# Finer-grained loading of x for the first projection, and the placement of the layer-2 ReLU while the closing pipeline drains

A Trainium2 kernel in raw Bass, reviewed for correctness before it was run.

## The reference

~~~python
import numpy as np
import jax
import jax.numpy as jnp
def _softmax(x, axis=-1):
    return jax.nn.softmax(x, axis=axis)
def _gelu(x):
    return jax.nn.gelu(x, approximate=True)
def _silu(x):
    return jax.nn.silu(x)
def _sigmoid(x):
    return jax.nn.sigmoid(x)
def _layernorm(x, axis=-1, eps=1e-05):
    m = jnp.mean(x, axis=axis, keepdims=True)
    v = jnp.var(x, axis=axis, keepdims=True)
    return (x - m) / jnp.sqrt(v + eps)
def _scatter_add(tgt, idx, src, axis=0):
    return tgt.at[idx].add(src)
def _segment_sum(src, seg, n):
    return jax.ops.segment_sum(src, seg, n)
kernel_name = 'mk_adj_resnorm_d1_adj_r2_3fdbcf'
def setup_inputs(seed: int=0):
    np.random.seed(seed)
    _w = jnp.asarray
    def _rec_inputs():
        import jax
        import jax.numpy as jnp
        _gk = jax.random.key(seed)
        x = -0.000929 + 1 * jax.random.normal(jax.random.fold_in(_gk, 1), (8192, 128), jnp.float32)
        _a = jax.random.bernoulli(jax.random.fold_in(_gk, 2), 0.000976562, (8192, 8192))
        _a = jnp.logical_or(_a, jnp.eye(8192, dtype=bool))
        _af = _a.astype(jnp.float32)
        _af = _af * jax.random.uniform(jax.random.fold_in(_gk, 3), (8192, 8192), jnp.float32, 0.05, 1)
        adj = _af
        return (x, adj)
    x, adj = _rec_inputs()
    def _L0_gnn_setup():
        import jax, jax.numpy as jnp
        import numpy as np
        N = 4096
        D = 128
        key = jax.random.key(seed)
        kx, ka, kw1, kw2 = jax.random.split(key, 4)
        x = jax.random.normal(kx, (N, D), dtype=jnp.float32)
        A = jax.random.uniform(ka, (N, N), dtype=jnp.float32)
        s = 0.05
        W1 = jax.random.normal(kw1, (D, D), dtype=jnp.float32) * s
        b1 = jnp.zeros((D,), dtype=jnp.float32)
        W2 = jax.random.normal(kw2, (D, D), dtype=jnp.float32) * s
        b2 = jnp.zeros((D,), dtype=jnp.float32)
        return {'x': x, 'A': A, 'W1': W1, 'b1': b1, 'W2': W2, 'b2': b2}
    _L0_gnn_all = _L0_gnn_setup()
    _L0_gnn_in = {k: v for k, v in _L0_gnn_all.items() if k in ('W1', 'b1', 'W2', 'b2')}
    del _L0_gnn_all
    return {'x': x, 'adj': adj, 'L0_gnn_W1': _L0_gnn_in['W1'], 'L0_gnn_b1': _L0_gnn_in['b1'], 'L0_gnn_W2': _L0_gnn_in['W2'], 'L0_gnn_b2': _L0_gnn_in['b2']}
def reference(x, adj, L0_gnn_W1, L0_gnn_b1, L0_gnn_W2, L0_gnn_b2):
    import jax
    import jax.numpy as jnp
    def _L0_gnn_ref(x, A, W1, b1, W2, b2):
        import jax, jax.numpy as jnp
        import numpy as np
        N = 4096
        D = 128
        h = jax.nn.relu(jnp.matmul(A, jnp.matmul(x, W1)) + b1)
        h = jax.nn.relu(jnp.matmul(A, jnp.matmul(h, W2)) + b2)
        return h
    x = _layernorm(x + _L0_gnn_ref(x, adj, L0_gnn_W1, L0_gnn_b1, L0_gnn_W2, L0_gnn_b2), axis=-1)
    return x
_drawn_inputs = setup_inputs
def setup_inputs(seed=0):
    import zlib
    import numpy as np
    out = dict(_drawn_inputs(seed))
    spreads = {'L0_gnn_b1': (0.0, 0.1), 'L0_gnn_b2': (0.0, 0.1)}
    factors = {}
    for name, (base, spread) in spreads.items():
        noise = np.random.default_rng([zlib.crc32(name.encode()), seed]).standard_normal(out[name].shape)
        drawn = base * np.exp(spread * noise) if base else spread * noise
        out[name] = jnp.asarray(drawn.astype(out[name].dtype))
    for name, factor in factors.items():
        out[name] = (out[name] * factor).astype(out[name].dtype)
    return out
~~~

## The kernel before

This version passed the check below.

~~~python
from contextlib import ExitStack
import concourse.bass as bass
from concourse import mybir
ALU = mybir.AluOpType
ACT = mybir.ActivationFunctionType
F32 = mybir.dt.float32
F32R = mybir.dt.float32r
P = 128
D = 128
BLOCK = 512
TILES = BLOCK // P
HALF = 2
CHUNKS = TILES // HALF
RING = 4
GROUP = 2
X_GROUP = 4
LAGS = 6
EPS = 1e-5
LAYER1, FUSED, AGAIN = "layer1", "fused", "again"
def row_plan(phase, blocks):
    known = GROUP * phase
    single = [(LAYER1, None, kb) for kb in range(known, blocks)]
    again = [(AGAIN, q, kb) for q in range(phase) for kb in range(known - GROUP, known)]
    fused = [(FUSED, None, kb) for kb in range(known)]
    begin = single[:-2][:2]
    light = begin + again + single[len(begin):-2]
    plan, used = [], 0
    for n, block in enumerate(light):
        plan.append(block)
        while used < len(fused) * (n + 1) // len(light):
            plan.append(fused[used])
            used += 1
    return plan + single[-2:]
class Row:
    def __init__(self, phase, blocks):
        self.phase, self.start = phase, GROUP * phase
        self.chunks = [(kind, q, kb, half) for kind, q, kb in row_plan(phase, blocks) for half in range(CHUNKS)]
        self.first, self.last = {}, {}
        for n, (kind, q, _, _) in enumerate(self.chunks):
            sums = {LAYER1: ["one"], FUSED: ["one", "two"], AGAIN: [q]}[kind]
            for s in sums:
                self.first.setdefault(s, n)
                self.last[s] = n
        self.leaving = sorted((s for s in self.last if s != "one"), key=lambda s: self.last[s])
        assert all(self.last[s] + RING < len(self.chunks) for s in self.leaving)
        assert len(self.chunks) % RING == 0
    def leaving_before(self, n):
        return [s for s in self.leaving if self.last[s] + RING == n]
    def row_of(self, q, r):
        return r + (GROUP * q - self.start)
def gnn_kernel(nc, a_t, x_t, w1, b1, w2, b2, ident, out):
    blocks = x_t.shape[1] // BLOCK
    phases = blocks // GROUP
    rows = [Row(p, blocks) for p in range(phases)]
    per_row = [len(r.chunks) for r in rows]
    in_dram = blocks * CHUNKS
    begins = [GROUP * sum(per_row[:p]) for p in range(phases + 1)]
    leaves = [GROUP * sum(len(r.leaving) for r in rows[:p]) for p in range(phases + 1)]
    closing = [(kb, half) for kb in range(blocks - GROUP, blocks) for half in range(CHUNKS)]
    assert len(closing) == RING and blocks % 2 == 0
    with ExitStack() as ctx:
        def sb(name, shape, dt=F32):
            return ctx.enter_context(nc.sbuf_tensor(name, shape, dt))
        def psum(name, shape):
            return ctx.enter_context(nc.psum_tensor(name, shape, F32))
        def sem(name):
            return ctx.enter_context(nc.semaphore(name))
        y_hi = sb("y_hi", [P, blocks, BLOCK], F32R)
        y_lo = sb("y_lo", [P, blocks, BLOCK], F32R)
        z_hi = sb("z_hi", [P, blocks, BLOCK], F32R)
        z_lo = sb("z_lo", [P, blocks, BLOCK], F32R)
        a_raw = sb("a_raw", [P, RING, HALF * BLOCK])
        a_hi = sb("a_hi", [P, RING, HALF * BLOCK], F32R)
        a_lo = sb("a_lo", [P, RING, HALF * BLOCK], F32R)
        side = sb("side", [P, blocks, BLOCK])
        row_t = sb("row_t", [P, 2, BLOCK])
        x_again = sb("x_again", [P, 2, BLOCK])
        result = sb("result", [P, 2, BLOCK])
        w1_sb = sb("w1_sb", [P, D])
        w2_sb = sb("w2_sb", [P, D])
        id_sb = sb("id_sb", [P, P])
        bias = sb("bias", [P, 2])
        stats = sb("stats", [P, TILES, 6])
        mean_var = sb("mean_var", [P, TILES, 2])
        eps = sb("eps", [P, 1])
        deviation = sb("deviation", [P, TILES])
        guess = sb("guess", [P, TILES])
        newton = sb("newton", [P, TILES])
        inverse = sb("inverse", [P, TILES])
        shift = sb("shift", [P, TILES])
        one = psum("one", [P, 2, BLOCK])
        two = psum("two", [P, BLOCK])
        again = psum("again", [P, 2, BLOCK])
        small = psum("small", [P, 2, BLOCK])
        w1_in, weights_in, eps_set = sem("w1_in"), sem("weights_in"), sem("eps_set")
        x_in = [sem(f"x_in{g}") for g in range(blocks // X_GROUP)]
        a_in = [sem(f"a_in{s}") for s in range(RING)]
        a_hi_made = sem("a_hi_made")
        a_lo_made = sem("a_lo_made")
        a_used = sem("a_used")
        y_summed, y_hi_made, y_lo_made = sem("y_summed"), sem("y_hi_made"), sem("y_lo_made")
        h1_made = sem("h1_made")
        z_summed, z_hi_made, z_lo_made = sem("z_summed"), sem("z_hi_made"), sem("z_lo_made")
        two_left = sem("two_left")
        h2_summed, h2_made = sem("h2_summed"), sem("h2_made")
        x_again_in = [sem(f"x_again_in{s}") for s in range(2)]
        residual_made, turned, measured = sem("residual_made"), sem("turned"), sem("measured")
        variance_made, rooted, inverted = sem("variance_made"), sem("rooted"), sem("inverted")
        shift_made, result_made = sem("shift_made"), sem("result_made")
        stored = [sem(f"stored{s}") for s in range(2)]
        def turns(eng, turn):
            for p, row in enumerate(rows):
                if p == 0:
                    for r in range(GROUP):
                        turn(row, r * per_row[p], r, r > 0)
                    continue
                with eng.Fori(0, GROUP) as j:
                    turn(row, j * per_row[p] + begins[p], j + row.start, True)
        def windows(eng, window):
            def at(w):
                window(w, w % 2, lambda lag: 0 <= w - lag < blocks)
            for w in range(LAGS):
                at(w)
            with eng.Fori(LAGS // 2, blocks // 2) as i:
                for parity in range(2):
                    window(i * 2 + parity, parity, lambda lag: True)
            for w in range(blocks, blocks + LAGS):
                at(w)
        def closing_base(w):
            return w * len(closing) + begins[phases]
        block = ctx.enter_context(nc.Block())
        @block.sync
        def _(sp):
            def load(n, base, chunk, first=False):
                if not first:
                    sp.wait_ge(a_lo_made, base + (n - RING + 1))
                sp.dma_start(a_raw[:, n % RING, :], a_t[chunk, :, :]).then_inc(a_in[n % RING], 16)
            def load_x(g):
                sp.dma_start(side[:, X_GROUP * g:X_GROUP * (g + 1), :],
                             x_t[:, X_GROUP * g * BLOCK:X_GROUP * (g + 1) * BLOCK]
                             .rearrange("p (b i) -> p b i", i=BLOCK)).then_inc(x_in[g], 16)
            def turn(row, base, r, later):
                if not later:
                    sp.dma_start(w1_sb[:, :], w1).then_inc(w1_in, 16)
                    load_x(0)
                for n, (kind, q, kb, half) in enumerate(row.chunks):
                    of = row.row_of(q, r) if kind == AGAIN else r
                    load(n, base, of * in_dram + (CHUNKS * kb + half), not later and n < RING)
                    if not later and n == 0:
                        sp.dma_start(w2_sb[:, :], w2).then_inc(weights_in, 16)
                        sp.dma_start(bias[:, 0:1], b1).then_inc(weights_in, 16)
                        sp.dma_start(bias[:, 1:2], b2).then_inc(weights_in, 16)
                        sp.dma_start(id_sb[:, :], ident).then_inc(weights_in, 16)
                    if not later and n % 4 == 2 and n // 4 + 1 < len(x_in):
                        load_x(n // 4 + 1)
            turns(sp, turn)
            def window(w, parity, has):
                for n, (kb, half) in enumerate(closing):
                    if has(0):
                        load(n, closing_base(w), w * in_dram + (CHUNKS * kb + half))
                    if n == 3 and has(5):
                        sp.wait_ge(result_made, w - 4)
                        sp.dma_start(out[w - 5, :, :], result[:, 1 - parity, :]).then_inc(stored[1 - parity], 16)
                    if n == 3 and has(2):
                        if has(4):
                            sp.wait_ge(residual_made, w - 3)
                        sp.dma_start(x_again[:, parity, :], x_t[:, bass.ds((w - 2) * BLOCK, BLOCK)])\
                            .then_inc(x_again_in[parity], 16)
            windows(sp, window)
            for parity in range(2):
                sp.wait_ge(stored[parity], 16 * (blocks // 2))
        @block.scalar
        def _(act):
            def round_chunk(n, base, first=False):
                act.wait_ge(a_in[n % RING], base * (16 // RING) + 16 * (n // RING + 1))
                if not first:
                    act.wait_ge(a_used, base + (n - RING + 1))
                nc.scalar.copy(a_hi[:, n % RING, :], a_raw[:, n % RING, :]).then_inc(a_hi_made, 1)
            def round_y(kb):
                act.wait_ge(y_summed, kb + 1)
                nc.scalar.copy(y_hi[:, kb, :], small[:, kb % 2, :]).then_inc(y_hi_made, 1)
            def round_z(r):
                act.wait_ge(z_summed, r + 1)
                nc.scalar.copy(z_hi[:, bass.ds(r, 1), :], small[:, 0:1, :]).then_inc(z_hi_made, 1)
            nc.scalar.preload_act_table(ACT.Sqrt)
            def turn(row, base, r, later):
                for n in range(len(row.chunks)):
                    if later and n == 6:
                        round_z(r - 1)
                    if not later and n < 2:
                        round_y(n)
                    if not later and n >= 5 and n % 2 == 1:
                        round_y(n // 2)
                    round_chunk(n, base, not later and n < RING)
            turns(act, turn)
            def window(w, parity, has):
                for n in range(len(closing)):
                    if n == 0 and has(1) and not has(2):
                        round_z(blocks - 1)
                    if n == (1 if has(0) else 0) and has(2):
                        act.wait_ge(h2_summed, w - 1)
                        h2_t = side[:, bass.ds(w - 2, 1), :]
                        nc.scalar.activation(h2_t, h2_t, ACT.Relu, bias=bias[:, 1:2]).then_inc(h2_made, 1)
                    if n == 2 and has(4):
                        act.wait_ge(shift_made, w - 3)
                        if has(6):
                            act.wait_ge(stored[parity], w * 8 - (32 + 8 * parity))
                    if n >= 2 and has(4):
                        for t in range(TILES // 2 * (n - 2), TILES // 2 * (n - 1)):
                            cols = slice(t * D, (t + 1) * D)
                            scaled = nc.scalar.activation(result[:, parity, cols], one[:, parity, cols], ACT.Identity,
                                                          scale=inverse[:, t:t + 1], bias=shift[:, t:t + 1])
                        if n == 3:
                            scaled.then_inc(result_made, 1)
                    if n == 3 and has(3):
                        if not has(4):
                            act.wait_ge(eps_set, 1)
                        act.wait_ge(variance_made, w - 2)
                        nc.scalar.activation(deviation[:, :], mean_var[:, :, 1], ACT.Sqrt, bias=eps[:, 0:1])\
                            .then_inc(rooted, 1)
                    if has(0):
                        round_chunk(n, closing_base(w))
            windows(act, window)
        @block.vector
        def _(dve):
            def rest_of_chunk(n, base):
                dve.wait_ge(a_hi_made, base + (n + 1))
                nc.vector.tensor_tensor(a_lo[:, n % RING, :], a_raw[:, n % RING, :], a_hi[:, n % RING, :],
                                        ALU.subtract).then_inc(a_lo_made, 1)
            def rest_of_y(kb):
                dve.wait_ge(y_hi_made, kb + 1)
                nc.vector.tensor_tensor(y_lo[:, kb, :], small[:, kb % 2, :], y_hi[:, kb, :],
                                        ALU.subtract).then_inc(y_lo_made, 1)
            def rest_of_z(r):
                dve.wait_ge(z_hi_made, r + 1)
                nc.vector.tensor_tensor(z_lo[:, bass.ds(r, 1), :], small[:, 0:1, :], z_hi[:, bass.ds(r, 1), :],
                                        ALU.subtract).then_inc(z_lo_made, 1)
            def make_h1(r, chunks, parity):
                dve.wait_ge(weights_in, 64)
                dve.wait_ge(a_used, chunks)
                nc.vector.tensor_scalar(row_t[:, 0, :], one[:, parity, :], bias[:, 0:1], 0.0, ALU.add, ALU.max)\
                    .then_inc(h1_made, 1)
            def take_out(s, row, base, r):
                dve.wait_ge(a_used, base + (row.last[s] + 1))
                of = r if s == "two" else row.row_of(s, r)
                total = side[:, bass.ds(of, 1), :]
                part = two[:, None, :] if s == "two" else again[:, s % 2:s % 2 + 1, :]
                if s == "two" or row.phase == 1:
                    nc.vector.tensor_copy(total, part).then_inc(two_left, 1)
                else:
                    nc.vector.tensor_tensor(total, part, total, ALU.add).then_inc(two_left, 1)
            nc.vector.memset(eps[:, :], EPS).then_inc(eps_set, 1)
            dve.wait_ge(eps_set, 1)
            nc.vector.memset(shift[:, :], 0.0).then_inc(two_left, 1)
            def turn(row, base, r, later):
                for n in range(len(row.chunks)):
                    if later and n == 3:
                        make_h1(r - 1, base, bass.ds((r - 1) % 2, 1))
                    if later and n == 6:
                        rest_of_z(r - 1)
                    if not later and n < 2:
                        rest_of_y(n)
                    if not later and n >= 5 and n % 2 == 1:
                        rest_of_y(n // 2)
                    for s in row.leaving_before(n):
                        take_out(s, row, base, r)
                    rest_of_chunk(n, base)
            turns(dve, turn)
            def window(w, parity, has):
                for n in range(len(closing)):
                    if n == 3 and has(0) and not has(1):
                        make_h1(blocks - 1, begins[phases], slice((blocks - 1) % 2, (blocks - 1) % 2 + 1))
                    if n == 0 and has(1) and not has(2):
                        rest_of_z(blocks - 1)
                    if n == 0 and has(4):
                        dve.wait_ge(rooted, w - 3)
                        if has(5):
                            dve.wait_ge(result_made, w - 4)
                        nc.vector.reciprocal(guess[:, :], deviation[:, :]).then_inc(inverted, 1)
                        dve.wait_ge(inverted, w * 4 - 15)
                        nc.vector.scalar_tensor_tensor(out=newton[:, :], in0=mean_var[:, :, 1], scalar=EPS,
                                                       in1=guess[:, :], op0=ALU.add, op1=ALU.mult)\
                            .then_inc(inverted, 1)
                        dve.wait_ge(inverted, w * 4 - 14)
                        nc.vector.scalar_tensor_tensor(out=newton[:, :], in0=newton[:, :], scalar=-0.5,
                                                       in1=guess[:, :], op0=ALU.mult, op1=ALU.mult)\
                            .then_inc(inverted, 1)
                        dve.wait_ge(inverted, w * 4 - 13)
                        nc.vector.scalar_tensor_tensor(out=inverse[:, :], in0=newton[:, :], scalar=1.5,
                                                       in1=guess[:, :], op0=ALU.add, op1=ALU.mult)\
                            .then_inc(inverted, 1)
                        dve.wait_ge(inverted, w * 4 - 12)
                        nc.vector.scalar_tensor_tensor(out=shift[:, :], in0=mean_var[:, :, 0], scalar=-1.0,
                                                       in1=inverse[:, :], op0=ALU.mult, op1=ALU.mult)\
                            .then_inc(shift_made, 1)
                    if n == 1 and has(3):
                        dve.wait_ge(turned, w - 2)
                        for t in range(TILES):
                            last = nc.vector.bn_stats(stats[:, t, :], one[:, 1 - parity, t * D:(t + 1) * D])
                        last.then_inc(measured, 1)
                        dve.wait_ge(measured, w - 2)
                    if n == (3 if has(0) else 0) and has(1):
                        dve.wait_ge(a_used, closing_base(w))
                        total = side[:, bass.ds(w - 1, 1), :]
                        nc.vector.tensor_tensor(total, again[:, 1 - parity:2 - parity, :], total, ALU.add)\
                            .then_inc(h2_summed, 1)
                    if has(0):
                        rest_of_chunk(n, closing_base(w))
                    if n == 1 and has(3):
                        for t in range(TILES):
                            last = nc.vector.bn_aggr(mean_var[:, t, :], stats[:, t, :])
                        last.then_inc(variance_made, 1)
            windows(dve, window)
        @block.gpsimd
        def _(pool):
            pool.wait_ge(z_summed, blocks)
            pool.wait_ge(weights_in, 64)
            def add_x(r, parity, first=False):
                if not first:
                    pool.wait_ge(turned, r - 1)
                pool.wait_ge(h2_made, r + 1)
                pool.wait_ge(x_again_in[parity], r * 8 + (16 - 8 * parity))
                nc.gpsimd.tensor_tensor(row_t[:, parity:parity + 1, :], side[:, bass.ds(r, 1), :], x_again[:, parity:parity + 1, :],
                                        ALU.add).then_inc(residual_made, 1)
            add_x(0, 0, True)
            add_x(1, 1, True)
            with pool.Fori(1, blocks // 2) as i:
                for parity in range(2):
                    add_x(i * 2 + parity, parity)
        @block.tensor
        def _(pe):
            def sum_chunk(n, base, targets, half, kb):
                slot = n % RING
                pe.wait_ge(a_lo_made, base + (n + 1))
                for t in range(HALF):
                    k = (HALF * half + t) * P
                    i = slice(t * BLOCK, (t + 1) * BLOCK)
                    for total, hi, lo, begins_here, ends_here in targets:
                        nc.tensor.matmul(total, lo[:, kb, k:k + P], a_hi[:, slot, i],
                                         start=begins_here and t == 0, stop=False)
                        nc.tensor.matmul(total, hi[:, kb, k:k + P], a_hi[:, slot, i], start=False, stop=False)
                        last = nc.tensor.matmul(total, hi[:, kb, k:k + P], a_lo[:, slot, i], start=False,
                                                stop=ends_here and t == HALF - 1)
                last.then_inc(a_used, 1)
            def sum_y(kb):
                if kb % X_GROUP == 0:
                    pe.wait_ge(x_in[kb // X_GROUP], 16)
                for t in range(TILES):
                    last = nc.tensor.matmul(small[:, kb % 2, t * D:(t + 1) * D], side[:, kb, t * P:(t + 1) * P],
                                            w1_sb[:, :], start=True, stop=True)
                last.then_inc(y_summed, 1)
            def sum_z(r):
                pe.wait_ge(weights_in, 64)
                pe.wait_ge(h1_made, r + 1)
                for t in range(TILES):
                    last = nc.tensor.matmul(small[:, 0, t * D:(t + 1) * D], row_t[:, 0, t * P:(t + 1) * P],
                                            w2_sb[:, :], start=True, stop=True)
                last.then_inc(z_summed, 1)
            def turn(row, base, r, later):
                if not later:
                    pe.wait_ge(w1_in, 16)
                    sum_y(0)
                    sum_y(1)
                left = (r - row.start) * len(row.leaving) + (leaves[row.phase] + 1)
                parity = r % 2 if row.phase == 0 else pe.snap(r % 2)
                for n, (kind, q, kb, half) in enumerate(row.chunks):
                    targets = []
                    if kind in (LAYER1, FUSED):
                        if not later and half == 0:
                            pe.wait_ge(y_lo_made, kb + 1)
                        targets.append((one[:, bass.ds(parity, 1), :], y_hi, y_lo,
                                        n == row.first["one"], n == row.last["one"]))
                    if kind == FUSED:
                        if n == row.first["two"]:
                            pe.wait_ge(two_left, left)
                        targets.append((two[:, :], z_hi, z_lo, n == row.first["two"], n == row.last["two"]))
                    if kind == AGAIN:
                        if n == row.first[q]:
                            pe.wait_ge(two_left, left + (row.leaving.index(q - 2) + 1 if q >= 2 else 0))
                        targets.append((again[:, q % 2, :], z_hi, z_lo, n == row.first[q], n == row.last[q]))
                    if kind in (FUSED, AGAIN) and half == 0:
                        pe.wait_ge(z_lo_made, kb + 1)
                    sum_chunk(n, base, targets, half, kb)
                    if later and n == 1:
                        sum_z(r - 1)
                    if not later and half == CHUNKS - 1 and kb + 2 < blocks:
                        sum_y(kb + 2)
            turns(pe, turn)
            def window(w, parity, has):
                for n, (kb, half) in enumerate(closing):
                    if has(0):
                        if n == 0 and has(2):
                            pe.wait_ge(h2_summed, w - 1)
                        elif n == 0:
                            pe.wait_ge(two_left, leaves[phases] + 1)
                        if kb == blocks - 1 and half == 0 and not has(1):
                            pe.wait_ge(z_lo_made, blocks)
                        sum_chunk(n, closing_base(w), [(again[:, parity, :], z_hi, z_lo, n == 0, n == RING - 1)],
                                  half, kb)
                        if n == 1 and not has(1):
                            sum_z(blocks - 1)
                    if n == 3 and has(2):
                        pe.wait_ge(residual_made, w - 1)
                        if has(4):
                            pe.wait_ge(result_made, w - 3)
                        for t in range(TILES):
                            last = nc.tensor.transpose(one[:, parity, t * D:(t + 1) * D],
                                                       row_t[:, parity, t * P:(t + 1) * P], id_sb[:, :])
                        last.then_inc(turned, 1)
            windows(pe, window)
def kernel(x, adj, L0_gnn_W1, L0_gnn_b1, L0_gnn_W2, L0_gnn_b2):
    import numpy as np
    import concourse.bacc as bacc
    from concourse.bass_utils import run_bass_kernel_spmd
    n = adj.shape[0]
    blocks = n // BLOCK
    a_t = np.asarray(adj).reshape(blocks, BLOCK, blocks, CHUNKS, HALF, P).transpose(0, 2, 3, 5, 4, 1)
    arrays = {
        "a_t": np.ascontiguousarray(a_t).reshape(blocks * blocks * CHUNKS, P, HALF * BLOCK),
        "x_t": np.ascontiguousarray(np.asarray(x).T),
        "w1": np.asarray(L0_gnn_W1),
        "b1": np.asarray(L0_gnn_b1).reshape(D, 1),
        "w2": np.asarray(L0_gnn_W2),
        "b2": np.asarray(L0_gnn_b2).reshape(D, 1),
        "ident": np.eye(P, dtype=np.float32),
    }
    nc = bacc.Bacc("TRN2", target_bir_lowering=False, num_devices=1, dynamic_dma_scratch_size=2048)
    ins = [nc.dram_tensor(name, a.shape, F32, kind="ExternalInput").ap() for name, a in arrays.items()]
    out = nc.dram_tensor("out", (blocks, P, BLOCK), F32, kind="ExternalOutput").ap()
    gnn_kernel(nc, *ins, out)
    result = run_bass_kernel_spmd(nc, [arrays], core_ids=[0]).results[0]["out"]
    return np.asarray(result).reshape(blocks, P, TILES, D).transpose(0, 2, 1, 3).reshape(n, D)
~~~

## The change

The transposed x is now fetched one 512-column block at a time, each block with its own semaphore, instead of in four groups of four blocks. The first projection can then start after a small transfer, and the x traffic is spread evenly between the adjacency chunks of the first row. In the closing pipeline the ReLU of the last row block moves one window earlier, into the first window that has no adjacency chunks left, so that the residual add, transpose and normalisation of that block can start sooner. The ReLU becomes a helper, `relu_h2(r)`, that is shared by its call sites.

~~~diff
--- before.py
+++ after.py
@@ -12,9 +12,8 @@
 HALF = 2
 CHUNKS = TILES // HALF
 RING = 4
 GROUP = 2
-X_GROUP = 4
 LAGS = 6
 EPS = 1e-5
 LAYER1, FUSED, AGAIN = "layer1", "fused", "again"
 def row_plan(phase, blocks):
@@ -92,9 +91,9 @@
         two = psum("two", [P, BLOCK])
         again = psum("again", [P, 2, BLOCK])
         small = psum("small", [P, 2, BLOCK])
         w1_in, weights_in, eps_set = sem("w1_in"), sem("weights_in"), sem("eps_set")
-        x_in = [sem(f"x_in{g}") for g in range(blocks // X_GROUP)]
+        x_in = [sem(f"x_in{g}") for g in range(blocks)]
         a_in = [sem(f"a_in{s}") for s in range(RING)]
         a_hi_made = sem("a_hi_made")
         a_lo_made = sem("a_lo_made")
         a_used = sem("a_used")
@@ -134,26 +133,25 @@
             def load(n, base, chunk, first=False):
                 if not first:
                     sp.wait_ge(a_lo_made, base + (n - RING + 1))
                 sp.dma_start(a_raw[:, n % RING, :], a_t[chunk, :, :]).then_inc(a_in[n % RING], 16)
-            def load_x(g):
-                sp.dma_start(side[:, X_GROUP * g:X_GROUP * (g + 1), :],
-                             x_t[:, X_GROUP * g * BLOCK:X_GROUP * (g + 1) * BLOCK]
-                             .rearrange("p (b i) -> p b i", i=BLOCK)).then_inc(x_in[g], 16)
+            def load_x(kb):
+                sp.dma_start(side[:, kb, :], x_t[:, kb * BLOCK:(kb + 1) * BLOCK]).then_inc(x_in[kb], 16)
             def turn(row, base, r, later):
                 if not later:
                     sp.dma_start(w1_sb[:, :], w1).then_inc(w1_in, 16)
                     load_x(0)
+                    load_x(1)
                 for n, (kind, q, kb, half) in enumerate(row.chunks):
                     of = row.row_of(q, r) if kind == AGAIN else r
                     load(n, base, of * in_dram + (CHUNKS * kb + half), not later and n < RING)
                     if not later and n == 0:
                         sp.dma_start(w2_sb[:, :], w2).then_inc(weights_in, 16)
                         sp.dma_start(bias[:, 0:1], b1).then_inc(weights_in, 16)
                         sp.dma_start(bias[:, 1:2], b2).then_inc(weights_in, 16)
                         sp.dma_start(id_sb[:, :], ident).then_inc(weights_in, 16)
-                    if not later and n % 4 == 2 and n // 4 + 1 < len(x_in):
-                        load_x(n // 4 + 1)
+                    if not later and half == 0 and kb + 2 < blocks:
+                        load_x(kb + 2)
             turns(sp, turn)
             def window(w, parity, has):
                 for n, (kb, half) in enumerate(closing):
                     if has(0):
@@ -181,8 +179,12 @@
                 nc.scalar.copy(y_hi[:, kb, :], small[:, kb % 2, :]).then_inc(y_hi_made, 1)
             def round_z(r):
                 act.wait_ge(z_summed, r + 1)
                 nc.scalar.copy(z_hi[:, bass.ds(r, 1), :], small[:, 0:1, :]).then_inc(z_hi_made, 1)
+            def relu_h2(r):
+                act.wait_ge(h2_summed, r + 1)
+                h2_t = side[:, bass.ds(r, 1), :]
+                nc.scalar.activation(h2_t, h2_t, ACT.Relu, bias=bias[:, 1:2]).then_inc(h2_made, 1)
             nc.scalar.preload_act_table(ACT.Sqrt)
             def turn(row, base, r, later):
                 for n in range(len(row.chunks)):
                     if later and n == 6:
@@ -196,12 +198,10 @@
             def window(w, parity, has):
                 for n in range(len(closing)):
                     if n == 0 and has(1) and not has(2):
                         round_z(blocks - 1)
-                    if n == (1 if has(0) else 0) and has(2):
-                        act.wait_ge(h2_summed, w - 1)
-                        h2_t = side[:, bass.ds(w - 2, 1), :]
-                        nc.scalar.activation(h2_t, h2_t, ACT.Relu, bias=bias[:, 1:2]).then_inc(h2_made, 1)
+                    if n == 1 and has(0) and has(2) or n == 0 and not has(0) and has(1):
+                        relu_h2(w - 2)
                     if n == 2 and has(4):
                         act.wait_ge(shift_made, w - 3)
                         if has(6):
                             act.wait_ge(stored[parity], w * 8 - (32 + 8 * parity))
@@ -211,8 +211,10 @@
                             scaled = nc.scalar.activation(result[:, parity, cols], one[:, parity, cols], ACT.Identity,
                                                           scale=inverse[:, t:t + 1], bias=shift[:, t:t + 1])
                         if n == 3:
                             scaled.then_inc(result_made, 1)
+                    if n == 3 and not has(0) and has(1):
+                        relu_h2(w - 1)
                     if n == 3 and has(3):
                         if not has(4):
                             act.wait_ge(eps_set, 1)
                         act.wait_ge(variance_made, w - 2)
@@ -319,10 +321,10 @@
                 if not first:
                     pool.wait_ge(turned, r - 1)
                 pool.wait_ge(h2_made, r + 1)
                 pool.wait_ge(x_again_in[parity], r * 8 + (16 - 8 * parity))
-                nc.gpsimd.tensor_tensor(row_t[:, parity:parity + 1, :], side[:, bass.ds(r, 1), :], x_again[:, parity:parity + 1, :],
-                                        ALU.add).then_inc(residual_made, 1)
+                nc.gpsimd.tensor_tensor(row_t[:, parity:parity + 1, :], side[:, bass.ds(r, 1), :],
+                                        x_again[:, parity:parity + 1, :], ALU.add).then_inc(residual_made, 1)
             add_x(0, 0, True)
             add_x(1, 1, True)
             with pool.Fori(1, blocks // 2) as i:
                 for parity in range(2):
@@ -342,10 +344,9 @@
                         last = nc.tensor.matmul(total, hi[:, kb, k:k + P], a_lo[:, slot, i], start=False,
                                                 stop=ends_here and t == HALF - 1)
                 last.then_inc(a_used, 1)
             def sum_y(kb):
-                if kb % X_GROUP == 0:
-                    pe.wait_ge(x_in[kb // X_GROUP], 16)
+                pe.wait_ge(x_in[kb], 16)
                 for t in range(TILES):
                     last = nc.tensor.matmul(small[:, kb % 2, t * D:(t + 1) * D], side[:, kb, t * P:(t + 1) * P],
                                             w1_sb[:, :], start=True, stop=True)
                 last.then_inc(y_summed, 1)
~~~

## The check

The check is the build for the chip, then a run in the instruction-level simulator with its race detector on. The run must end, and the outputs must be finite and agree with the reference within bounds. The ways it can end:

A. it passes
B. a data race: two accesses to the same memory (SBUF, PSUM or DRAM) that nothing orders, a PSUM bank conflict among them
C. a semaphore race: a wait that different increments can meet, or an increment or clear that is not ordered with a wait and can change what the wait sees
D. deadlock or hang: instructions wait on each other for ever, whether the build finds the cycle, the simulator stops, or the run times out
E. NaN or inf turns up in an output or on the way
F. wrong values: finite, but they differ from the reference by more than the check allows
G. a read of memory that was never written or still holds another tile's data, or an access out of bounds
H. the build refuses the kernel: no space, an operand or instruction that the hardware rules do not allow, or a check of the builder such as low-precision accumulation
I. the chip stops the program with an error

## The review, before the run

With N = 8192, `blocks` is 16, there are 8 phases, and `closing` has four chunks. Two areas change: the x loads in row 0, and the ACT ReLU in the closing windows.

**x loads, coverage.** `row_plan(0, 16)` has no fused or again blocks, so row 0 runs kb = 0..15 in order with halves 0 and 1. SP issues `load_x(0)` and `load_x(1)` up front. It then issues `load_x(kb + 2)` at half 0 for kb = 0..13, so all 16 blocks are loaded exactly once. PE calls `sum_y(0)`, `sum_y(1)` and then `sum_y(kb + 2)` after half 1 for the same kb. Each call waits on `x_in[kb]` for 16, and each semaphore receives one DMA. No two transfers share a count.

**x loads, deadlock.** `load_x(k)` follows `load` of chunk 2k-4, which waits for `a_lo_made >= 2k-7`. DVE first needs block k in `rest_of_y(k)`, just before chunk 2k+1. By then it has already made every chunk through 2k, so SP is never held behind the block it must supply. For k = 2, the load is issued after chunk 0 with no wait at all.

**x loads, shapes and reuse.** `side[:, kb, :]` and the x_t slice are both [128, 512] F32. The next writer of `side` is `take_out` in phase 1. It waits on `a_used` from PE work that comes after PE waited on every `x_in`, so the DMA write, the PE read and the DVE write are ordered. The reuse of `small[:, kb % 2]` is still guarded by `y_lo_made >= kb+1` before the chunks of kb.

**Leftover names and semaphores.** `X_GROUP` and `len(x_in)` have no remaining uses. The kernel's named semaphores rise from 36 to 48, under the 256 on the core, of which some are reserved.

**ReLU, coverage.** For w = 2..15, `n == 1 and has(0) and has(2)` gives rows 0..13 as before. The dynamic loop covers w = 6..15 with every `has` true, so it emits only this call. At w = 16, `has(0)` is false and `has(1)` is true, so n = 0 does row 14 and n = 3 does row 15. From w = 17, `has(1)` is false and nothing is emitted. That makes 16 ReLUs, one per row in order, so `h2_made` reaches 16. All its increments come from ACT in order, so no wait can be met by a different increment.

**ReLU of row 15, the least trusted place.** It waits for `h2_summed >= 16`. DVE makes that increment at w = 16, n = 0.
- Before it, DVE waits for `rooted >= 13` and `result_made >= 12`. ACT supplied both by the end of w = 15.
- DVE then waits for `a_used` at `closing_base(16)`, which PE reaches with the last chunk of w = 15, before that window's transposes.
- At n = 2, ACT waits for `shift_made >= 13`, which DVE makes at w = 16, n = 0. At n = 3 it increments `result_made` to 13 before the new ReLU.
- After the ReLU, ACT waits for `variance_made >= 14`. DVE makes it at n = 1 from `turned >= 14`, which comes from PE at w = 15. That needs `residual_made >= 14`, hence ReLU 13, which ACT issued at w = 15.

No cycle appears.

**Consequences of the earlier ReLU.** `add_x(15)` still waits for `turned >= 14` before it overwrites `row_t[:, 1]`, and for `x_again_in[1] >= 128`, the eighth load of that slot. PE writes `one[:, 1]` at w = 17 only after `residual_made >= 16` and `result_made >= 14`, so the PSUM bank is free of ACT and DVE reads. The in-place ReLU on `side[15]` starts after the DVE sum that wrote it. GpSimd reads that slot only after `h2_made >= 16`. GpSimd may be reading `side[14]` at the same time, but those are different bytes.

**Numerics.** The arithmetic is unchanged. The gpsimd edit is only a line break. Nothing unwritten becomes readable, since every `side` block is loaded before its matmul.

Chances: A 94%, B 2%, C 1%, D 1%, E 0.3%, F 0.7%, G 0.3%, H 0.6%, I 0.1%.

Forecast: A.

## The result

The version passed the check.

## Why

The version passed. The explanation below is read from the code. No run with a wait removed or a call moved is shown, so every slip named here is "not run".

**Block loads against the first projection.** With 16 blocks, row 0 visits kb = 0..15 in order, two chunks each. SP issues `load_x(0)` and `load_x(1)` first. It then calls `load_x(kb + 2)` between chunk 2kb and chunk 2kb + 1, for kb = 0..13, so each block is loaded once.

PE calls `sum_y(kb + 2)` after chunk 2kb + 1. SP loads that chunk after it has issued `load_x(kb + 2)`. So when PE reaches `pe.wait_ge(x_in[kb], 16)` for a block from 2 on, the transfer is already issued. Blocks 0 and 1 are issued before any adjacency chunk. No cycle can form here.

Each `x_in[kb]` receives exactly one DMA of 16, so no other transfer can fill its count.

Two small slips would break this (not run):
- Keeping the guard `if kb % X_GROUP == 0` around the wait, with one semaphore per block, would leave block 1, which is summed right after `sum_y(0)`, with nothing ordering the DMA write before the matmul read.
- Dropping `load_x(1)` would leave PE waiting for ever in `sum_y(1)`.

**Reuse of `side` and `small`.** `take_out` first writes `side` in phase 1, after `dve.wait_ge(a_used, base + (row.last[s] + 1))`. PE has by then passed every `x_in` wait and every read of x. `small[:, kb % 2, :]` is rewritten for kb + 2 only after PE has passed `pe.wait_ge(y_lo_made, kb + 1)`, which follows the ACT and DVE reads of that bank.

**Number of ReLUs.** The condition `n == 1 and has(0) and has(2) or n == 0 and not has(0) and has(1)` gives rows 0..13 in w = 2..15 and row 14 at w = 16. The new call at n = 3 gives row 15 at w = 16. At w = 17 `has(1)` is false, so nothing is emitted. That is 16 in row order, and `h2_made` ends at 16.

Had the n = 0 branch tested `has(2)` instead of `has(1)`, w = 17 would have emitted row 15 again. Bias and ReLU would be applied twice, with the second in-place write unordered with the GpSimd read (not run).

**Row 15 moved up.** In ACT's order at w = 16, `result_made` reaches 13, then comes `relu_h2(w - 1)`, then the wait for `variance_made`. The ReLU needs `h2_summed` at 16. DVE makes it at w = 16, n = 0, after `rooted` 13, `result_made` 12 and `a_used` at `closing_base(16)`. ACT's and PE's work of w = 15 supplies all three, so DVE needs nothing that ACT does after the ReLU.

One window earlier, at w = 15 before the last `round_chunk`, the ReLU of row 15 (there `relu_h2(w)`) would have deadlocked. ACT would wait for a sum that needs the last chunk, and ACT itself still had to round that chunk (not run).

**After the ReLU.** GpSimd reads `side[15]` only after `h2_made` 16, and overwrites `row_t[:, 1]` only after `turned` 14. The x block for row 15 is loaded by SP at w = 17, after `result_made` 13 and `residual_made` 14. Neither depends on row 15.

**Not settled.** The result does not show whether either change saves time. It also does not say which of these orderings were close in time during the run.

## On a chip

The chip run is open: nothing shown ran there, and the simulator does not settle real DMA timing. The new x loads do follow the rule on the Trainium skill's page "DMA: Bandwidth & Descriptors" that each transfer in flight should have its own semaphore, waited to the full 16. The same page puts 75% of peak bandwidth at about 1 MiB per DMA, and these loads fall from 1 MiB to 256 KiB, so any gain in speed would have to be measured.

## The review in hindsight

The forecast was right. Two steps decided it: evaluating the new ReLU condition window by window, which gave 16 calls in row order, and tracing what DVE needs before it makes `h2_summed` 16. The second showed that every supplier of that sum has acted by the end of w = 15, so DVE needs nothing for it that ACT does after the new ReLU.

The argument for the x loads is sound, but it goes through DVE's counts. A shorter one was available: for k from 2 on, SP issues `load_x(k)` before the load of the chunk that PE sums just before `sum_y(k)`.

There is one small gap. The review names the eighth `x_again` load that row 15 needs, but it does not trace SP's waits before that load at w = 17. They are `result_made` 13 and `residual_made` 14, and both are met without row 15.

## What to carry to other kernels

When a grouped load is split, check three things together: each piece is issued exactly once, each piece has its own completion semaphore (or the wait takes the full count of a shared one), and the consumer now waits for every piece instead of one per group. When a step moves earlier in a software pipeline, expand its conditions for the first and last windows and count the calls. Then list what the producer of its input still needs from the engine that now waits earlier.
